# A change to a kernel

A Trainium2 kernel in raw Bass. Each change is traced through the code before it is run; then its result is given, and at the end why.

## The inputs

From the reference program:

~~~python
kernel_name = 'mk_adj_resnorm_d4_adj_64_8d98d6'
~~~

The reference program's inputs, by name, type and shape:

~~~text
x: float32 [16, 1024, 64]
adj: int32 [16, 1024, 1024]
L0_gnn_W: float32 [64, 64]
L0_gnn_a: float32 [128]
L1_gnn_W: float32 [64, 64]
L1_gnn_a: float32 [128, 1]
L1_gnn_bias: float32 [1, 64]
L2_gnn_Wq: float32 [64, 512]
L2_gnn_bq: float32 [512]
L2_gnn_Wk: float32 [64, 512]
L2_gnn_bk: float32 [512]
L2_gnn_Wv: float32 [64, 512]
L2_gnn_bv: float32 [512]
L2_gnn_edge_bias: float32 [5, 8]
L2_gnn_Wp: float32 [512, 64]
L2_gnn_bp: float32 [64]
L3_gnn_lin_w: float32 [64, 64]
L3_gnn_lin_b: float32 [64]
L3_gnn_W_w: float32 [64, 128]
L3_gnn_a: float32 [64, 1]
~~~

## The kernel

This version passes the check below. Parts that the changes do not touch are left out, as marked.

~~~python
from contextlib import ExitStack
import concourse.bass as bass
from concourse import mybir
F32 = mybir.dt.float32
F32R = mybir.dt.float32r
BF16 = mybir.dt.bfloat16
I32 = mybir.dt.int32
ALU = mybir.AluOpType
ACT = mybir.ActivationFunctionType
AX = mybir.AxisListType
P = 128
B, N, F = 16, 1024, 64
NT = N // P
H, HP = 8, 4
TYPES = 5
HALF = N // 2
MASKED = -9.0e15
CODE = 2.0 ** -100
ALPHA = (0.2, 0.1, 0.2)
GAIN = tuple((1.0 - a) / a for a in ALPHA)
EPS = 1e-5
TILES2 = H * NT
STEPS2 = HP * NT
QUADS = STEPS2 // 2
MOVED = QUADS - 1
LAG = 5
# ... lines 27 to 32 stand in the diff
def extra_use(s):
    pair, t = divmod(s, NT)
    if t == 6 and pair:
        return ("heads", pair - 1)
    if pair + 1 < HP:
        return {3: ("q", 2 * pair + 2), 4: ("q", 2 * pair + 3), 5: ("vw", pair + 1)}.get(t)
    return None
def in_quad(n):
    s, h = divmod(n, 2)
    k, half = divmod(s, 2)
    return k, half, h, k < MOVED
def moved_before(k):
    return len(range(k % 4, k, 4))
MOVES = tuple(len(range(r, MOVED, 4)) for r in range(4))
def ahead_uses():
    uses = []
    for layer in range(2):
        uses += [("column", 1), ("values", 1)] if layer else []
        uses += [("a", layer * NT + t) for t in range(NT)]
        uses += [("outA", layer), ("xTa", layer)]
    return uses + [("q", 0), ("q", 1), ("vw", 0)]
def layer2_uses(tail):
    uses = [("tile3", 0)] if tail else []
    for s in range(STEPS2):
        if extra_use(s):
            uses.append(extra_use(s))
        if tail and s == 1:
            uses.append(("out3", 0))
        uses += [("tile", n) for n in (2 * s, 2 * s + 1) if not in_quad(n)[3]]
    return uses + [("heads", HP - 1)]
def numbered(uses):
    return {name: n for n, name in enumerate(uses)}
FIRST = numbered(ahead_uses() + layer2_uses(False))
BODY = numbered([("xT2", 0), ("v3", 0)] + ahead_uses() + layer2_uses(True))
# ... lines 67 to 72 left out
def side_work(u, ahead):
    act = dve = pe = 0.0
    T, kk = divmod(u, 16)
    act += {2: 1.0}.get(u, 0.0) + (1.3 if T and kk == 4 else 0.0) + (0.6 if T == NT // 2 + 1 and kk == 2 else 0.0)
    dve += {3: 1.2}.get(u, 0.0) + (1.6 if T and kk == 3 else 0.0) + (1.2 if T and kk == 6 else 0.0)
    pe += {0: 0.4, 3: 0.4}.get(kk, 0.0) + (1.0 if T and kk == 14 else 0.0)
# ... lines 79 to 81 left out
    if layer < 2:
        tiles = v < 4 * NT
        act += (1.1 if v % 4 == 2 and tiles else 0.0) + (1.3 if v % 4 == 0 and 4 <= v <= 4 * NT else 0.0)
        act += {28: 0.6, 43: 0.6, 47: 0.6, 55: 1.0 + 2.0 * layer}.get(v, 0.0)
        dve += (1.2 if v % 4 == 1 and 5 <= v <= 4 * NT + 1 else 0.0) + (1.3 if v % 4 == 3 and tiles else 0.0)
        dve += {46: 3.4, 48: 4.0, 51: 0.8 + 0.8 * layer}.get(v, 0.0)
        pe += (0.9 if v % 4 == 0 and tiles else 0.0) + {17: 1.8, 25: 1.8, 33: 1.8, 41: 1.8, 44: 1.0, 53: 1.0}.get(v, 0.0)
    act += {58: 1.0, 62: 0.8, SPAN + 59: 1.0, SPAN + 63: 1.0}.get(u, 0.0)
    dve += {59: 1.2, SPAN + 56: 1.2, SPAN + 60: 1.2, SPAN + 64: 1.2}.get(u, 0.0)
    dve += 1.2 if u % 10 == 3 and u < 80 else 0.0
    pe += {56: 1.8, 60: 1.8, SPAN + 57: 1.1, SPAN + 58: 1.8, SPAN + 61: 1.1, SPAN + 64: 1.1}.get(u, 0.0)
# ... lines 93 to 109 left out
def build(nc, x, xT, adj, W0, W0T, a0T, W1, W1T, a1T, bias1, WqT, bq, WkT, bk, WvT, bv, edge_bias, Wp, bp,
          lin_w, lin_wT, lin_b, W_wT, a3, out):
    with ExitStack() as ctx:
        def sb(name, shape, dt=F32):
            return ctx.enter_context(nc.sbuf_tensor(name, shape, dt))
        def sem(name):
            return ctx.enter_context(nc.semaphore(name))
        psum = ctx.enter_context(nc.psum_tensor("psum", [P, 8, HALF], F32))
        def banks(first):
            return psum[:, first:first + 2, :].rearrange("p a b -> p (a b)")
# ... lines 120 to 200 left out
        def quad_of(first):
            return work[:, first:first + 4, :].rearrange("p a b -> p (a b)")
        blocks = [quad_of(8), quad_of(12)]
        quadT = [quad_of(4), quad_of(16), spare[:]]
# ... lines 205 to 218 left out
        s_setup = sem("s_setup")
        s_vec = sem("s_vec")
        s_typed = sem("s_typed")
        s_pool = sem("s_pool")
        s_xin = sem("s_xin")
        s_xin_free = sem("s_xin_free")
        s_adj = [sem(f"s_adj{i}") for i in range(2)]
        s_adj_free = sem("s_adj_free")
        s_mask_next = sem("s_mask_next")
        s_first_mask = sem("s_first_mask")
        s_mask = sem("s_mask")
        s_top = sem("s_top")
        s_top_all = sem("s_top_all")
        s_flag = sem("s_flag")
        s_turned = sem("s_turned")
        s_turn_free = sem("s_turn_free")
        s_hi_a = sem("s_hi_a")
        s_relu_a = sem("s_relu_a")
        s_probs_a = sem("s_probs_a")
        s_blocks_a = sem("s_blocks_a")
        s_moved_a = sem("s_moved_a")
        s_pv_a = sem("s_pv_a")
        s_copied_a = sem("s_copied_a")
        s_min_a = sem("s_min_a")
        s_elu_a = sem("s_elu_a")
        s_var_a = sem("s_var_a")
        s_rstd_a = sem("s_rstd_a")
        s_xn_a = sem("s_xn_a")
        s_xTa = sem("s_xTa")
        s_column0 = sem("s_column0")
        s_column0_read = sem("s_column0_read")
        s_values0 = sem("s_values0")
        s_values0_read = sem("s_values0_read")
        s_beta = sem("s_beta")
        s_beta4 = sem("s_beta4")
        s_scores = sem("s_scores")
        s_relu = sem("s_relu")
        s_leaky = sem("s_leaky")
# ... lines 257 to 262 stand in the diff
        s_acc = sem("s_acc")
        s_accA = sem("s_accA")
        s_var2 = sem("s_var2")
        s_rstd2 = sem("s_rstd2")
        s_xn2 = sem("s_xn2")
        s_side = sem("s_side")
        s_side_act = sem("s_side_act")
        s_side_dve = sem("s_side_dve")
        s_ucol_dve = sem("s_ucol_dve")
        s_ring_act = sem("s_ring_act")
        s_ring_dve = sem("s_ring_dve")
        s_ring_free = sem("s_ring_free")
        s_top3 = sem("s_top3")
        s_probs3 = sem("s_probs3")
        s_blocks3 = sem("s_blocks3")
        s_moved3 = sem("s_moved3")
        s_pv3 = sem("s_pv3")
        s_copied3 = sem("s_copied3")
        s_min3 = sem("s_min3")
        s_elu3 = sem("s_elu3")
        s_var3 = sem("s_var3")
        s_rstd3 = sem("s_rstd3")
        s_xn3 = sem("s_xn3")
        s_store = sem("s_store")
        SETUP = 19
        FROM_ONE = (s_turn_free, s_turned, s_ring_free, s_store)
        ONE = 1
        first = (FIRST, 0)
        def body(g):
            return (BODY, len(FIRST) + g * len(BODY))
        last = (LAST, len(FIRST) + (B - 1) * len(BODY))
        def fill(eng, it, name):
            eng.wait_ge(s_turn_free, ONE + it[1] + it[0][name])
        def filled(eng, it, name):
            eng.wait_ge(s_turned, ONE + it[1] + it[0][name] + 1)
        def in_sbuf(eng, it, name):
            eng.wait_ge(s_turn_free, ONE + it[1] + it[0][name] + 1)
        block = ctx.enter_context(nc.Block())
        loads = []
        @block.sync
        def _(sp):
            def load(dst, src):
                loads.append(1)
                with nc.allow_non_contiguous_dma(reason="small constants"):
                    sp.dma_start(dst, src).then_inc(s_load, 16)
            def ready(sem_, value):
                if not isinstance(value, int):
                    value = sp.to_reg(value)
                    sp.wait_ge(s_setup, SETUP)
                sp.wait_ge(sem_, value)
            def load_x(g):
                sp.dma_start(x_in[:], x[bass.ds(g, 1)].rearrange("a (t p) f -> p (a t) f", p=P)).then_inc(s_xin, 16)
                sp.dma_start(xT_in, xT[bass.ds(g, 1)].rearrange("a f n -> f (a n)")).then_inc(s_xin, 16)
            def load_adj(g, t):
                sp.dma_start(adj_in[:, t % 2, :],
                             adj[bass.ds(g, 1), t * P:(t + 1) * P, :].rearrange("a p j -> p (a j)")).then_inc(s_adj[t % 2], 16)
            def next_adj(g, t):
# ... lines 320 to 328 stand in the diff
            def move_quads(g, more, tail):
                ready(s_moved_a, (g * NT + NT) * MOVE_DONE)
                if more:
                    ready(s_xin_free, g + 1)
                    load_x(g + 1)
                    next_adj(g + 1, 0)
                    next_adj(g + 1, 1)
                for k in range(MOVED):
                    ready(s_blocks, g * 4 * MOVED + 4 * k + 4)
                    if k >= 3:
                        ready(s_pv, g * QUADS + k - 2)
                    if k == 0 and tail is not None:
                        ready(s_pv3, tail * NT + NT)
# ... lines 342 to 348 stand in the diff
            def move_pair(g, m):
                ready(s_blocks_a, g * 2 * NT + 2 * m + 2)
                if m or not_first(g):
                    ready(s_pv_a, g * NT + m)
                move(pairA_T.rearrange("p (a y) -> p a y", a=4), blocksA[m % 2], s_moved_a)
            def move_tile(g, T):
                ready(s_blocks3, g * (NT - 1) + T + 1)
                if T:
                    ready(s_pv3, g * NT + T)
                move(tile3T.rearrange("p (a y) -> p a y", a=4), blocks3, s_moved3)
            def copy_mask():
                sp.dma_start(mask[:], mask_next[:]).then_inc(s_mask, 16)
            def layer3(g):
                move_pair(g + 1, 0)
                move_pair(g + 1, 1)
                move_tile(g, 0)
                move_pair(g + 1, 2)
                move_pair(g + 1, 3)
                move_tile(g, 1)
                move_tile(g, 2)
                move_tile(g, 3)
                move_pair(g + 1, 4)
                move_pair(g + 1, 5)
                move_tile(g, 4)
                move_pair(g + 1, 6)
                move_pair(g + 1, 7)
                move_tile(g, 5)
                move_tile(g, 6)
                ready(s_ring_free, ONE + g * GROUPS + GROUPS - 15)
                copy_mask()
            def store(g):
                ready(s_xn3, g * 2 + 2)
                sp.dma_start(out[bass.ds(g, 1)].rearrange("a (t p) f -> p (a t) f", p=P), yout[:]).then_inc(s_store, 16)
            load(WS[:, 0, 0:F], W0)
# ... lines 383 to 415 left out
            with sp.Fori(0, B - 2) as g:
                layer3(g)
                move_quads(g + 1, True, g)
            layer3(B - 2)
            move_quads(B - 1, False, B - 2)
            for T in range(NT - 1):
                move_tile(B - 1, T)
            store(B - 1)
            sp.wait_ge(s_store, ONE + 16 * B)
        LOADED = 16 * len(loads)
        @block.tensor
        def _(pe):
# ... lines 428 to 443 left out
            pe.wait_ge(s_setup, SETUP)
            pe.wait_ge(s_const, 6)
            def both_ready(free, sem_, value):
                if not isinstance(value, int):
                    free, value = pe.to_reg(free), pe.to_reg(value)
                    pe.wait_ge(s_setup, SETUP)
                pe.wait_ge(s_turn_free, free)
                pe.wait_ge(sem_, value)
            def turn_rows(src, width=P):
                for t in range(NT):
                    mm = pe.transpose(turn[0:width, t * P:(t + 1) * P], src(t), ident[:])
                return mm
            def from_xT(dst, weights, src=xTa):
                for c in range(2):
                    mm = pe.matmul(dst[:, c * HALF:(c + 1) * HALF], weights, src[:, c * HALF:(c + 1) * HALF],
# ... lines 459 to 466 left out
            def make_values(dst, src, w):
                for j in range(NT):
                    mm = pe.matmul(dst[:, j * P:j * P + w.shape[1]], src[:, j * P:(j + 1) * P], w, start=True, stop=True)
# ... lines 470 to 510 left out
            def pv_pair(g, m):
# ... lines 512 to 518 left out
                pe.wait_ge(s_moved_a, (g * NT + m + 1) * MOVE_DONE)
                src = pairA_T.rearrange("p (a b t i) -> p b a t i", a=4, t=2, i=32)
                cols = slice(HALF + p % 2 * 2 * P, HALF + p % 2 * 2 * P + 2 * P)
                for j in range(NT):
                    half = slice(F * (j % 2), F * (j % 2) + F)
                    dst = outT[half, cols].rearrange("p (t a i) -> p a t i", t=2, a=4)
                    mm = pe.matmul(dst, values[layer][:, j, :], src[:, j, :, :, :], start=(j < 2), stop=(j >= NT - 2))
# ... lines 526 to 566 left out
            def slot_free(g, n, tail):
                if n >= 2:
                    pe.wait_ge(s_leaky, g * TILES2 + n - 1)
                elif tail is not None:
                    pe.wait_ge(s_probs3, tail * NT + NT - 1 + n)
            def scores(g, it, n, tail):
                slot = score[n % 2]
                s, h = divmod(n, 2)
                pair, t = divmod(s, NT)
                rows_ = slice(t * P, (t + 1) * P)
                if n == 0:
                    pe.wait_ge(s_mask, g * 16 + 16)
                if t == 0:
                    in_sbuf(pe, it, ("q", 2 * pair + h))
                slot_free(g, n, tail)
                for c in range(2):
                    cols = slice(c * HALF, (c + 1) * HALF)
                    pe.matmul(slot[:, cols], ident_b[:], mask[:, t, cols], start=True, stop=False)
                for k, left in enumerate((q_hi[:, pair % 2, h, rows_], q_lo[:, pair % 2, h, rows_])):
                    for c in range(2):
                        cols = slice(c * HALF, (c + 1) * HALF)
                        mm = pe.matmul(slot[:, cols], left, x_split[:, cols], start=False, stop=(k == 1))
                mm.then_inc(s_scores, 1)
            def turn_tile(g, it, n):
                fill(pe, it, ("tile", n))
                pe.wait_ge(s_probs, g * TILES2 + n + 1)
                turned(turn_rows(lambda t: probs[n % 4][:, t * P:(t + 1) * P]))
            def pv_quad(g, it, k, part_, tail):
                pair, tt = divmod(k, 4)
                if part_ == 0:
                    if tt == 0:
                        in_sbuf(pe, it, ("vw", pair))
                    if tt % 2 == 0 and pair:
                        pe.wait_ge(s_copied, g * 2 * HP + 2 * pair - (tt == 0))
                    if k == 0 and tail is not None:
# ... lines 602 to 608 stand in the diff
                    for h in range(2):
                        dst = outT[F * h:F * h + F, cols].rearrange("p (t a i) -> p a t i", t=2, a=4)
                        mm = pe.matmul(dst, vw[:, pair % 2, j, F * h:F * h + F],
                                       src[:, j, :, h, :].rearrange("p a (t i) -> p a t i", t=2),
                                       start=(j == 0), stop=(j == NT - 1))
                if part_ == 1:
                    mm.then_inc(s_pv, 1)
            def pv_last(it, half):
                in_sbuf(pe, it, ("tile", TILES2 - 3 + 2 * half))
                src = last_rows[half].rearrange("p (b a h i) -> p b a h i", a=4, h=2, i=32)
                cols = slice((NT - 2 + half) * P, (NT - 1 + half) * P)
                for j in range(NT):
                    for h in range(2):
                        mm = pe.matmul(outT[F * h:F * h + F, cols], vw[:, (HP - 1) % 2, j, F * h:F * h + F],
                                       src[:, j, :, h, :], start=(j == 0), stop=(j == NT - 1))
                if half == 1:
                    mm.then_inc(s_pv, 1)
            def turn_heads(g, it, pair):
                fill(pe, it, ("heads", pair))
                pe.wait_ge(s_copied, g * 2 * HP + 2 * pair + 2)
                turned(turn_rows(lambda t: heads_T[:, t * P:(t + 1) * P]))
            def layer2(g, it, tail):
                scores(g, it, 0, tail)
                if tail is not None:
                    turn_tile3(tail, it)
                scores(g, it, 1, tail)
                for s in range(STEPS2 - 1):
                    n = 2 * s
                    extra = extra_use(s)
                    scores(g, it, n + 2, tail)
                    if extra:
                        if extra[0] == "heads":
                            turn_heads(g, it, extra[1])
                        elif extra[0] == "q":
                            make_q(g, it, extra[1])
                        else:
                            make_vw(g, it, extra[1])
                    if tail is not None and s == 0:
                        in_sbuf(pe, it, ("tile3", 0))
                        pv_tile(tail, NT - 1)
                    if tail is not None and s == 1:
                        turn_out3(tail, it)
                    if s >= LAG:
                        pv_quad(g, it, (s - LAG) // 2, (s - LAG) % 2, tail)
                    if not in_quad(n)[3]:
                        turn_tile(g, it, n)
                    scores(g, it, n + 3, tail)
                    if not in_quad(n)[3]:
                        turn_tile(g, it, n + 1)
                pv_quad(g, it, MOVED - 2, 0, tail)
                turn_tile(g, it, TILES2 - 2)
                pv_quad(g, it, MOVED - 2, 1, tail)
                turn_tile(g, it, TILES2 - 1)
                pv_last(it, 0)
                pv_quad(g, it, MOVED - 1, 0, tail)
                pv_quad(g, it, MOVED - 1, 1, tail)
                pv_last(it, 1)
                turn_heads(g, it, HP - 1)
# ... lines 667 to 670 left out
            def pv_tile(g, T):
# ... lines 672 to 675 left out
                src = tile3T.rearrange("p (a b i) -> p b a i", a=4, i=32)
                for j in range(NT):
                    half = slice(F * (j % 2), F * (j % 2) + F)
                    dst = outT[half, T % 4 * P:(T % 4 + 1) * P].rearrange("p (a i) -> p a i", a=4)
                    mm = pe.matmul(dst, values[3][:, j, :], src[:, j, :, :], start=(j < 2), stop=(j >= NT - 2))
                mm.then_inc(s_pv3, 1)
# ... lines 682 to 685 left out
            def layer3(g, it, more):
                pe.wait_ge(s_leaky, g * TILES2 + TILES2)
                if more:
# ... lines 689 to 696 left out
                if more:
                    pe.wait_ge(s_values0_read, g + 2)
                from_xT(score[0], G_of(0)).then_inc(s_side, 1)
                if more:
# ... lines 701 to 704 left out
                for u in range(GROUPS):
# ... lines 706 to 733 left out
                    if T and kk == 14:
                        pe.wait_ge(s_moved3, (g * (NT - 1) + T) * MOVE_DONE)
                        pv_tile(g, T - 1)
                    if more:
                        ahead(g + 1, it, u)
            first_products(0)
            for u in range(GROUPS):
                ahead(0, first, u)
            layer2(0, first, None)
            with pe.Fori(0, B - 1) as g:
                layer3(g, body(g), True)
                layer2(g + 1, body(g), g)
            layer3(B - 1, last, False)
            turn_tile3(B - 1, last)
            in_sbuf(pe, last, ("tile3", 0))
            pv_tile(B - 1, NT - 1)
            turn_out3(B - 1, last)
        @block.scalar
        def _(act):
# ... lines 753 to 760 left out
            def values_copy(g, it, layer):
# ... lines 762 to 765 left out
                parts = (turn if layer else score[0]).rearrange("p (j c) -> p j c", c=P)
                act.activation(values[layer], parts[:, :, 0:F], ACT.Copy)
                act.activation(sbias[:].unsqueeze(2), parts[:, :, F:F + 1], ACT.Copy, scale=GAIN[layer])\
# ... lines 769 to 798 left out
            def q_high(it, h, count):
                filled(act, it, ("q", h))
                act.activation(q_hi[:, h // 2 % 2, h % 2, :], turn, ACT.Identity, bias=q_bias[:, h:h + 1])\
                   .then_inc(count, 1)
# ... lines 803 to 833 left out
            def relu(g, n):
# ... lines 835 to 838 left out
                if n >= 4:
                    act.wait_ge(s_blocks, g * 4 * MOVED + n - 3)
# ... lines 841 to 849 left out
            def copy_out(g, pair, c):
                if pair and c == 0:
                    act.wait_ge(s_acc, g * HP + pair + 1)
                act.wait_ge(s_pv, g * QUADS + 4 * pair + 2 * c + 2)
                cols = slice(c * HALF, (c + 1) * HALF)
                act.activation(heads_T[:, cols], outT[:, cols], ACT.Copy).then_inc(s_copied, 1)
            def layer2(g, it, tail):
                vw_copy(it, 0)
                if tail is not None:
                    exp3(tail, NT - 1)
                relu(g, 0)
                relu(g, 1)
                for s in range(STEPS2):
                    pair, t = divmod(s, NT)
                    n = 2 * s
                    more = s + 1 < STEPS2
                    extra = extra_use(s)
                    exps(g, n)
                    if more:
                        relu(g, n + 2)
                    if extra and extra[0] == "q":
                        q_high(it, extra[1], s_hi)
                    if extra and extra[0] == "vw":
                        vw_copy(it, extra[1])
                    exps(g, n + 1)
                    if more:
                        relu(g, n + 3)
                    if tail is not None and s == 0:
                        copy_out3(tail, 1)
                    if tail is not None and s == 4:
                        elu3(tail)
                    if t == 1 and pair:
                        copy_out(g, pair - 1, 0)
                    if t == 5 and pair:
                        copy_out(g, pair - 1, 1)
                copy_out(g, HP - 1, 0)
                copy_out(g, HP - 1, 1)
# ... lines 887 to 892 left out
            def copy_out3(g, c):
                if c == 0:
                    act.wait_ge(s_store, ONE + g * 16)
                act.wait_ge(s_pv3, g * NT + 4 * c + 4)
# ... lines 897 to 900 left out
            def layer3(g, it, more):
                if more:
# ... lines 903 to 909 left out
                src = score[0].rearrange("p (a b) -> p a b", b=32)
                act.activation(ucol[0:F, :, :], src[0:F, :, 0:16], ACT.Copy, scale=mag[0:F, 0:1]).then_inc(s_side_act, 1)
# ... lines 912 to 916 left out
                for u in range(GROUPS):
# ... lines 918 to 922 left out
                    for q in act_units(u, more):
# ... lines 924 to 929 left out
                    if more:
                        ahead(g + 1, it, u)
            column_high(0, first, 0)
            values_copy(0, first, 0)
            for u in range(GROUPS):
                ahead(0, first, u)
            layer2(0, first, None)
            with act.Fori(0, B - 1) as g:
                layer3(g, body(g), True)
                layer2(g + 1, body(g), g)
            layer3(B - 1, last, False)
            exp3(B - 1, NT - 1)
            copy_out3(B - 1, 1)
            elu3(B - 1)
        @block.vector
        def _(dve):
# ... lines 946 to 950 left out
            def ready(sem_, value):
                if not isinstance(value, int):
                    value = dve.to_reg(value)
                    dve.wait_ge(s_setup, SETUP)
                dve.wait_ge(sem_, value)
            setup_count = [0]
            def done(ins):
                setup_count[0] += 1
                ins.then_inc(s_setup, 1)
# ... lines 960 to 965 left out
            for l in range(2):
                done(dve.tensor_copy(WS[:, l, F:F + 1], psum[0:F, 0, 2 * l:2 * l + 1]))
                done(dve.tensor_copy(WD[:, l, :], psum[0:F, 0, 2 * l + 1:2 * l + 2].to_broadcast([F, P])))
            aq = psum[:, 1, :].rearrange("p (h f) -> p h f", h=H)
            for k in range(2):
                done(dve.tensor_scalar(Aq[:, :, k, :], aq, F ** -0.5, None, ALU.mult))
            done(dve.tensor_copy(Cv[:].rearrange("p a b -> p (a b)"), psum[:, 2, :]))
            link(dve.tensor_scalar(q_bias[:], psum[:, 5, 0:H], F ** -0.5, None, ALU.mult))
            done(dve.tensor_tensor(bp_b[:], bp_b[:], psum[:, 6, 0:F], ALU.add))
            link(dve.tensor_scalar(cbeta[:], psum[0:F + 1, 3, 0:H], GAIN[2] * F ** -0.5, None, ALU.mult))
            done(dve.scalar_tensor_tensor(out=cbeta[F:F + 1, :], in0=eb[F:F + 1, 1, :], scalar=GAIN[2],
                                          in1=cbeta[F:F + 1, :], op0=ALU.mult, op1=ALU.add))
            for s in range(2):
                for k in range(2):
                    done(dve.tensor_copy(G[:, s, k, :], psum[0:F + 1, 4, s * F:(s + 1) * F]))
            link(dve.tensor_tensor(delta[:], eb[:], eb[:, 1:2, :].to_broadcast([P, TYPES, H]), ALU.subtract))
            done(dve.tensor_scalar(delta[:], delta[:], GAIN[2], None, ALU.mult))
# ... lines 983 to 985 left out
            done(dve.scalar_tensor_tensor(out=mag[:], in0=a3_s[:], scalar=1.0 - ALPHA[2], in1=sgn[:], op0=ALU.mult,
                                          op1=ALU.mult))
            done(dve.tensor_copy(pick[0:F, 15:16], sgn[0:F, :]))
            done(dve.tensor_copy(pick[F:P, 31:32], sgn[F:P, :]))
            done(dve.tensor_scalar(lin3[0:F, :], sgn[0:F, 0:1].to_broadcast([F, P]),
                                   ALPHA[2] / (1.0 - ALPHA[2]), None, ALU.mult))
            done(dve.memset(neg_half[:], -0.5))
            assert setup_count[0] == SETUP, setup_count
            SETUP_STEPS = chain[0]
            dve.wait_ge(s_setup, SETUP)
# ... lines 996 to 1020 left out
            def blocks_a(g, m):
                if m % 2 == 0 and (m >= 4 or not_first(g)):
                    dve.wait_ge(s_moved_a, (g * NT + m // 2 - 1) * MOVE_DONE)
                dve.wait_ge(s_probs_a, g * 2 * NT + m + 1)
                dst = blocksA[m // 2 % 2].rearrange("p (c b t i) -> p c b t i", c=4, t=2, i=32)
                dve.transpose(dst[:, :, :, m % 2, :], by_part(probsA))\
                   .then_inc(s_blocks_a, 1)
            def single_out(it, name, y, low, sums, bias, res, done):
                single_read(it, name, y, sums)
                in_sbuf(dve, it, name)
                single_elu(y, low, bias, res, done)
# ... lines 1032 to 1036 left out
            def single_elu(y, low, bias, res, done):
                link(dve.tensor_tensor(y, y, rinv[:, 0:NT].unsqueeze(2).to_broadcast([P, NT, F]), ALU.mult))
                if bias is not None:
                    link(dve.tensor_tensor(y, y, bias[:].unsqueeze(1).to_broadcast([P, NT, F]), ALU.add))
                dve.tensor_scalar(low, y, 0.0, None, ALU.min).then_inc(done, 1)
# ... lines 1042 to 1059 left out
            def scaled_to(places, centred, done):
                for half in (slice(0, NT // 2), slice(NT // 2, NT)):
                    for dst in places:
                        ins = dve.tensor_tensor(dst[:, half, :], centred[:, half, :],
                                                rstd[:, half].unsqueeze(2).to_broadcast([P, NT // 2, F]), ALU.mult)
                    ins.then_inc(done, 1)
# ... lines 1066 to 1097 left out
                    dve.wait_ge(s_hi_a, g * HIS_A + 3)
                    dve.tensor_tensor(x_split[F:P, :], turn[F:P, :], x_split[F:P, :].bitcast(F32), ALU.subtract)\
                       .then_inc(s_turn_free, 1)
                if u == SPAN + 60:
                    q_low(it, 0, g)
                if u == SPAN + 64:
                    q_low(it, 1, g)
                if u % 10 == 3 and u < 80:
                    if u == 3:
                        dve.wait_ge(s_mask_next, g + 1)
                    top_of(u // 10)
                if u == 81:
                    dve.tensor_reduce(top_code[:, 0:1], top_codes[:], AX.X, ALU.max).then_inc(s_top, 1)
            def leaky(g, n, flagged):
                if not flagged:
                    ready(s_relu, g * TILES2 + n + 1)
                    dve.tensor_tensor_reduce(probs[n % 4], score[n % 2], probs[n % 4], -ALPHA[2], 3.0e38, ALU.add,
                                             ALU.min, least[:, n % 4:n % 4 + 1]).then_inc(s_leaky, 1)
                    return
                s, h = divmod(n, 2)
                pair, t = divmod(s, NT)
                head = 2 * pair + h
                scaled = probs[n % 4]
                ready(s_relu, g * TILES2 + n + 1)
                typed(dve.tensor_scalar(scaled, score[n % 2], GAIN[2], beta4[:, t, head:head + 1], ALU.mult, ALU.add))
                for k in range(2, TYPES):
                    for cols in (slice(0, HALF), slice(HALF, N)):
                        typed(dve.tensor_scalar(part, mask[:, t, cols], k * CODE, delta[:, k, head:head + 1],
                                                ALU.is_equal, ALU.mult))
                        typed(dve.tensor_tensor(scaled[:, cols], scaled[:, cols], part, ALU.add))
                typed(dve.scalar_tensor_tensor(out=scaled, in0=scaled, scalar=ALPHA[2], in1=scaled, op0=ALU.mult,
                                               op1=ALU.max))
                dve.tensor_tensor_reduce(scaled, scaled, scaled, -0.5 / GAIN[2], 3.0e38, ALU.add, ALU.min,
                                         least[:, n % 4:n % 4 + 1]).then_inc(s_leaky, 1)
# ... lines 1132 to 1139 stand in the diff
                    dve.transpose(dst[:, :, :, h, half, :], by_part(probs[n % 4]))\
                       .then_inc(s_blocks, 1)
                    return
                if h == 0 and half == 0:
                    dve.wait_ge(s_mask_next, g + 2)
                if h == 0 and half == 1:
                    dve.wait_ge(s_pv, g * QUADS + MOVED - 2)
                filled(dve, it, ("tile", n))
                dst = last_rows[half].rearrange("p (b a h i) -> p b a h i", a=4, h=2, i=32)
                dve.tensor_copy(dst[:, :, :, h, :], turn.rearrange("p (b a i) -> p b a i", a=4, i=32))\
                   .then_inc(s_turn_free, 1)
            def pair_times(by):
                dve.tensor_tensor(z2.rearrange("p t h f -> p (t h) f"),
                                  turn.rearrange("p (t f) -> p t f", f=F),
                                  by[:].unsqueeze(2).to_broadcast([P, 2 * NT, F]), ALU.mult).then_inc(s_turn_free, 1)
            def pair_out(g, it, pair):
                link(dve.reciprocal(rinv[:], rowsum[:, pair % 2, :]))
                if pair:
                    dve.wait_ge(s_acc, g * HP + pair + 1)
                filled(dve, it, ("heads", pair))
                pair_times(rinv)
            def layer2(g, it, flagged, tail):
                if tail is not None:
                    top_tile3(tail, NT - 1)
                leaky(g, 0, flagged)
                if tail is not None:
                    copy_tile3(it)
                leaky(g, 1, flagged)
                for s in range(STEPS2):
                    n = 2 * s
                    more = s + 1 < STEPS2
                    extra = extra_use(s)
                    if extra and extra[0] == "heads":
                        pair_out(g, it, extra[1])
                    if more:
                        leaky(g, n + 2, flagged)
                    if extra and extra[0] == "q":
                        q_low(it, extra[1], g)
                    turn_tile(g, it, n)
                    if more:
                        leaky(g, n + 3, flagged)
                    turn_tile(g, it, n + 1)
                    if tail is not None:
                        if s == 2:
                            out3_read(it)
                        if s == 3:
                            out3_elu(it)
                        if s == 5:
                            norm3_stats(tail)
                        if s == 6:
                            norm3_rest()
                        if s == 8:
                            final3(tail)
            def either_layer2(g, it, tail):
# ... lines 1194 to 1196 left out
                with dve.If(top_type > 1):
                    typed_base[:] = [g * TYPED, 0]
                    layer2(g, it, True, tail)
                    assert typed_base[1] == TYPED, typed_base
                with dve.Else():
                    chain[0] = links
                    layer2(g, it, False, tail)
# ... lines 1204 to 1208 left out
            def blocks_tile3(g, T):
                if T:
                    dve.wait_ge(s_moved3, (g * (NT - 1) + T) * MOVE_DONE)
# ... lines 1212 to 1227 left out
            def norm3_rest():
                norm_rest(yout[:], zb3, s_var3)
            def final3(g):
                dve.wait_ge(s_rstd3, g + 1)
                scaled_to((yout[:],), zb3, s_xn3)
            def layer3(g, it, more):
                link(dve.reciprocal(rinv[:], rowsum[:, (HP - 1) % 2, :]))
                dve.wait_ge(s_acc, g * HP + HP)
# ... lines 1236 to 1243 left out
                if more:
# ... lines 1245 to 1250 left out
                for u in range(GROUPS):
# ... lines 1252 to 1257 left out
                    for q in [q for q in range(4) if q not in act_units(u, more)]:
# ... lines 1259 to 1264 left out
                    if more:
                        ahead(g + 1, it, u)
            LINKS_A, LINKS_2, LINKS_2N, LINKS_3, LINKS_T = 15, HP - 1, 6, NT, 7
# ... lines 1268 to 1270 left out
            column_low(first, 0, 0)
            for u in range(GROUPS):
                ahead(0, first, u)
            either_layer2(0, first, None)
            assert chain[0] == LINKS_A + LINKS_2, chain
            with dve.Fori(0, B - 1) as g:
                chain[:] = [0, g * BODY_LINKS + FIRST_LINKS]
                layer3(g, body(g), True)
                either_layer2(g + 1, body(g), g)
                assert chain[0] == BODY_LINKS, chain
            chain[:] = [0, (B - 1) * BODY_LINKS + FIRST_LINKS]
            layer3(B - 1, last, False)
            top_tile3(B - 1, NT - 1)
# ... lines 1284 to 1286 left out
            norm3_stats(B - 1)
            norm3_rest()
            final3(B - 1)
        @block.gpsimd
        def _(pool):
# ... lines 1292 to 1306 left out
            pool.wait_ge(s_setup, SETUP)
            def convert(k, base, t):
                arrived = pool.to_reg((k * (NT // 2) + t // 2 + 1) * 16)
                before = pool.to_reg(base + 2 * t) if t else None
                pool.wait_ge(s_setup, SETUP)
                pool.wait_ge(s_adj[t % 2], arrived)
                if t:
                    pool.wait_ge(s_pool, before)
                pool.tensor_scalar(mask_next[:, t, :], adj_in[:, t % 2, :], float(TYPES - 1), CODE, ALU.min, ALU.mult)\
                    .then_inc(s_pool, 1)
                pool.tensor_scalar(no_edge[:], adj_in[:, t % 2, :], 0.0, MASKED, ALU.is_le, ALU.mult)\
                    .then_inc(s_adj_free, 1)
                pool.wait_ge(s_adj_free, k * NT + t + 1)
                pool.tensor_tensor(mask_next[:, t, :], mask_next[:, t, :], no_edge[:], ALU.add).then_inc(
                    s_mask_next if t == NT - 1 else s_pool, 1)
            def largest(g):
                at = pool.to_reg(g + 1)
                pool.wait_ge(s_setup, SETUP)
                pool.wait_ge(s_top, at)
                pool.partition_all_reduce(top_code[:, 1:2], top_code[:, 0:1], P, bass.bass_isa.ReduceOp.max)\
                    .then_inc(s_top_all, 1)
                pool.wait_ge(s_setup, SETUP)
                pool.wait_ge(s_top_all, at)
                pool.tensor_scalar(flag[:], top_code[:, 1:2], 0.0, 1.0 / CODE, ALU.max, ALU.mult)\
                    .then_inc(s_flag, 1)
            def inverse_deviation(var, done, count):
                pool.wait_ge(var, count)
                pool.tensor_tensor(rstd[:], rstd[:], neg_half[:], ALU.pow).then_inc(done, 1)
            CONV = 2 * NT - 1
            def add_pair(g, it, pair):
                for k in range(2):
                    if k == 0:
                        in_sbuf(pool, it, ("heads", pair))
                        pool.wait_ge(s_acc, g * HP + pair + 1)
                    else:
                        pool.wait_ge(s_accA, g * (HP - 1) + pair + 1)
                    pool.tensor_tensor(acc[:], acc[:], z2[:, :, k, :], ALU.add).then_inc(
                        s_accA if k == 0 else s_acc, 1)
            def ahead(g):
# ... lines 1346 to 1377 stand in the diff
        'edge_bias', 'Wp', 'bp', 'lin_w', 'lin_wT', 'lin_b', 'W_wT', 'a3']
def kernel(x, adj, L0_gnn_W, L0_gnn_a, L1_gnn_W, L1_gnn_a, L1_gnn_bias, L2_gnn_Wq, L2_gnn_bq, L2_gnn_Wk, L2_gnn_bk,
           L2_gnn_Wv, L2_gnn_bv, L2_gnn_edge_bias, L2_gnn_Wp, L2_gnn_bp, L3_gnn_lin_w, L3_gnn_lin_b, L3_gnn_W_w,
           L3_gnn_a):
    import numpy as np
    import concourse.bacc as bacc
    from concourse.bass_utils import run_bass_kernel_spmd
    def t(a):
        return np.ascontiguousarray(np.asarray(a).T)
    x = np.asarray(x)
    data = dict(
        x=x, xT=np.ascontiguousarray(x.transpose(0, 2, 1)), adj=adj,
        W0=L0_gnn_W, W0T=t(L0_gnn_W), a0T=t(np.asarray(L0_gnn_a).reshape(2, F)),
        W1=L1_gnn_W, W1T=t(L1_gnn_W), a1T=t(np.asarray(L1_gnn_a).reshape(2, F)), bias1=L1_gnn_bias,
        WqT=t(L2_gnn_Wq), bq=L2_gnn_bq, WkT=t(L2_gnn_Wk), bk=L2_gnn_bk, WvT=t(L2_gnn_Wv), bv=L2_gnn_bv,
        edge_bias=L2_gnn_edge_bias, Wp=L2_gnn_Wp, bp=L2_gnn_bp,
        lin_w=L3_gnn_lin_w, lin_wT=t(L3_gnn_lin_w), lin_b=L3_gnn_lin_b, W_wT=t(L3_gnn_W_w), a3=L3_gnn_a)
    nc = bacc.Bacc("TRN2", target_bir_lowering=False, num_devices=1, dynamic_dma_scratch_size=1024)
    arrays, args = {}, []
    for name in _INS:
        a = np.ascontiguousarray(data[name])
        arrays[f"in_{name}"] = a
        args.append(nc.dram_tensor(f"in_{name}", a.shape, mybir.dt.from_np(a.dtype), kind="ExternalInput").ap())
    args.append(nc.dram_tensor("out", (B, N, F), F32, kind="ExternalOutput").ap())
    build(nc, *args)
    r = run_bass_kernel_spmd(nc, [arrays], core_ids=[0])
    return r.results[0]["out"]
~~~

## The check

Each version is built for the chip and then run in the instruction-level simulator with its race detector on. The run must end, and the outputs must be finite and agree with the reference within bounds. A version can fail by a data race, a semaphore race, a deadlock, NaN or inf, wrong values, a read of memory that it has not written, or a refusal by the build. The simulator fills memory that was never written with NaN and refuses most reads of bytes that still belong to an earlier tile.

## Change 1, to the kernel above

~~~diff
--- before.py
+++ after.py
@@ -27,6 +27,8 @@
 GROUPS = NT * 16
 KEEP = 16
 MOVE_DONE = 16 * 16
+SP_DONE = 12 * 16
+REST_DONE = 4 * 16
 SPAN = 63
 HIS_A = 5
 HIS = H - 2 + 1
@@ -257,6 +259,7 @@
         s_probs = sem("s_probs")
         s_blocks = sem("s_blocks")
         s_moved = [sem(f"s_quad_moved{i}") for i in range(4)]
+        s_moved_rest = [sem(f"s_quad_moved_rest{i}") for i in range(4)]
         s_pv = sem("s_pv")
         s_copied = sem("s_copied")
         s_hi = sem("s_hi")
@@ -320,9 +323,9 @@
                 ready(s_adj_free, g * NT + t - 1)
                 load_adj(g, t)
             ADJ_AFTER = {2: (2,), 3: (3,), 4: (4,), 8: (5,), 10: (6,), 11: (7,)}
-            def move(dst, src, done):
+            def move(dst, src, done, turns=4):
                 parts = src.rearrange("p (c y) -> p c y", c=4)
-                for turn_ in range(4):
+                for turn_ in range(turns):
                     for a in range(4):
                         c = (a + turn_) % 4
                         sp.dma_start(dst[32 * c:32 * c + 32, a, :], parts[32 * a:32 * a + 32, c, :]).then_inc(done, 16)
@@ -342,7 +345,7 @@
                     dst = quadT[k % 3].rearrange("p (a y) -> p a y", a=4)
                     if k == 4 and tail is not None:
                         store(tail)
-                    move(dst, blocks[k % 2], s_moved[k % 4])
+                    move(dst, blocks[k % 2], s_moved[k % 4], 3)
                     if more:
                         for t in ADJ_AFTER.get(k, ()):
                             next_adj(g + 1, t)
@@ -602,7 +605,8 @@
                         pe.wait_ge(s_copied3, tail * 2 + 2)
                     if k == 2:
                         pe.wait_ge(s_beta4, g + 1)
-                    pe.wait_ge(s_moved[k % 4], g * (MOVES[k % 4] * MOVE_DONE) + (moved_before(k) + 1) * MOVE_DONE)
+                    pe.wait_ge(s_moved[k % 4], g * (MOVES[k % 4] * SP_DONE) + (moved_before(k) + 1) * SP_DONE)
+                    pe.wait_ge(s_moved_rest[k % 4], g * (MOVES[k % 4] * REST_DONE) + (moved_before(k) + 1) * REST_DONE)
                 src = quadT[k % 3].rearrange("p (a b h x) -> p b a h x", a=4, h=2, x=F)
                 cols = slice(2 * tt * P, 2 * tt * P + 2 * P)
                 for j in range(part_ * NT // 2, (part_ + 1) * NT // 2):
@@ -1132,8 +1136,9 @@
             def turn_tile(g, it, n):
                 k, half, h, moved = in_quad(n)
                 if moved and k >= 2 and half == 0 and h == 0:
-                    dve.wait_ge(s_moved[(k - 2) % 4],
-                                g * (MOVES[(k - 2) % 4] * MOVE_DONE) + (moved_before(k - 2) + 1) * MOVE_DONE)
+                    r, count = (k - 2) % 4, moved_before(k - 2) + 1
+                    dve.wait_ge(s_moved[r], g * (MOVES[r] * SP_DONE) + count * SP_DONE)
+                    dve.wait_ge(s_moved_rest[r], g * (MOVES[r] * REST_DONE) + count * REST_DONE)
                 if moved:
                     dve.wait_ge(s_probs, g * TILES2 + n + 1)
                     dst = blocks[k % 2].rearrange("p (c b h t i) -> p c b h t i", c=4, h=2, t=2, i=32)
@@ -1346,32 +1351,51 @@
                 inverse_deviation(s_var_a, s_rstd_a, g * 2 + 1)
                 largest(g)
                 inverse_deviation(s_var_a, s_rstd_a, g * 2 + 2)
-            def layer2(g, it, more):
+            def move_rest(g, k, tail):
+                filled_ = pool.to_reg(g * 4 * MOVED + 4 * k + 4)
+                free = pool.to_reg(g * QUADS + k - 2) if k >= 3 else None
+                before = None if tail is None else pool.to_reg({0: tail * NT + NT}.get(k, 1))
+                pool.wait_ge(s_setup, SETUP)
+                pool.wait_ge(s_blocks, filled_)
+                if free is not None:
+                    pool.wait_ge(s_pv, free)
+                if k == 0 and tail is not None:
+                    pool.wait_ge(s_pv3, before)
+                pool.wait_ge(s_setup, SETUP)
+                to = quadT[k % 3].rearrange("p (a y) -> p a y", a=4)
+                parts = blocks[k % 2].rearrange("p (c y) -> p c y", c=4)
+                for a in range(4):
+                    c = (a + 3) % 4
+                    pool.dma_start(to[32 * c:32 * c + 32, a, :], parts[32 * a:32 * a + 32, c, :])\
+                        .then_inc(s_moved_rest[k % 4], 16)
+            CONVERTED_AFTER = {0: 0, 1: 1, 4: 2, 5: 3, 6: 4, 9: 5, 11: 6, 13: 7}
+            def layer2(g, it, more, tail):
                 pool.wait_ge(s_xn_a, g * 4 + 4)
                 pool.tensor_tensor(acc[:], xdup[:, :, 0, :], bp_b[:].unsqueeze(1).to_broadcast([P, NT, F]), ALU.add)\
                     .then_inc(s_acc, 1)
-                for pair in range(HP):
-                    if more:
-                        if pair == 0:
-                            copied = pool.to_reg(g * 16 + 16)
-                            pool.wait_ge(s_setup, SETUP)
-                            pool.wait_ge(s_mask, copied)
-                        for t in ((0, 1, 2), (3, 4, 5), (6, 7), ())[pair]:
-                            convert(g + 1, g * CONV + 3, t)
-                    if pair + 1 < HP:
-                        add_pair(g, it, pair)
+                if more:
+                    copied = pool.to_reg(g * 16 + 16)
+                    pool.wait_ge(s_setup, SETUP)
+                    pool.wait_ge(s_mask, copied)
+                for k in range(MOVED):
+                    move_rest(g, k, tail)
+                    if k % 4 == 3 and k > 4:
+                        add_pair(g, it, k // 4 - 1)
+                    if more and k in CONVERTED_AFTER:
+                        convert(g + 1, g * CONV + 3, CONVERTED_AFTER[k])
+                add_pair(g, it, HP - 2)
             ahead(0)
-            layer2(0, first, True)
+            layer2(0, first, True, None)
             with pool.Fori(0, B - 2) as g:
                 inverse_deviation(s_var2, s_rstd2, g + 1)
                 ahead(g + 1)
                 inverse_deviation(s_var3, s_rstd3, g + 1)
-                layer2(g + 1, body(g), True)
+                layer2(g + 1, body(g), True, g)
             inverse_deviation(s_var2, s_rstd2, B - 1)
             ahead(B - 1)
             inverse_deviation(s_var3, s_rstd3, B - 1)
             pool.sem_inc(s_mask_next, 1)
-            layer2(B - 1, body(B - 2), False)
+            layer2(B - 1, body(B - 2), False, B - 2)
             inverse_deviation(s_var2, s_rstd2, B)
             inverse_deviation(s_var3, s_rstd3, B)
 _INS = ['x', 'xT', 'adj', 'W0', 'W0T', 'a0T', 'W1', 'W1T', 'a1T', 'bias1', 'WqT', 'bq', 'WkT', 'bk', 'WvT', 'bv',
~~~

### Trace

1. The hunks, in diff order:
   - Constants: `SP_DONE = 192`, `REST_DONE = 64`.
   - Semaphores: four new `s_moved_rest[i]`.
   - `move` takes `turns=4`; `move_quads` passes 3, so SP issues 12 of the 16 sub-block DMAs of a quad on `s_moved[k % 4]`.
   - `pv_quad` on PE waits for `s_moved` in units of 192 and `s_moved_rest` in units of 64.
   - `turn_tile` on DVE waits for both before refilling `blocks[k % 2]`.
   - Pool gains `move_rest` (the fourth turn, 4 DMAs). `layer2` is reordered: converts come after chosen k, `add_pair` after k = 7, k = 11 and the end. Its callers pass `tail`.

2. Do the two halves of a quad move cover it once? SP takes `c = (a + turn_) % 4` for turns 0, 1, 2; Pool takes `c = (a + 3) % 4`. For a = 0..3 Pool writes c = 3, 0, 1, 2, pairs that SP does not touch. The operands are 32-partition SBUF slices with the partition in dim 0, plain copies without transpose. The Trainium skill's DMA page lists plain copies issued from GpSimd as software-generated DMAs, so the engine is legal. The pieces are disjoint and complete.

3. Counts. STEPS2 = 32, QUADS = 16, MOVED = 15, so MOVES = (4, 4, 4, 3). For k = 0, `moved_before` = 0: the waits are g·768 + 192 and g·256 + 64. For k = 14, residue 2, `moved_before` = 3: 4·192 and 4·64. SP posts 12·16 and Pool 4·16 per quad. The sums agree with the constants.

4. Can increments of quad k+4 meet a wait meant for quad k on `s_moved_rest[k % 4]`? `move_rest(k+4)` first waits for `s_pv` at g·16 + k + 2, so quads 0..k+1 are done, and PE had waited for the full count of k. DVE's wait for the rest of k is made at quad k+2, whose `s_blocks` increments precede those of k+4. This closes.

5. Destination reuse: `quadT[k % 3]` was last read by quad k−3. `if k >= 3 else None` gives a wait for g·QUADS + k − 2, i.e. quads 0..k−3. For k = 0 with a tail, `s_pv3` at tail·8 + 8 protects the tile of layer 3. For k = 1, 2 Pool's program order follows that wait. Pool lacks SP's `ready(s_moved_a, ...)`, but `s_blocks` comes from DVE after `s_probs`, which follows PE's scores, and those follow PE's `pv_pair`, which waits for `s_moved_a`. The ordering is transitive.

6. Can the adjacency loads and converts block each other? SP loads t = 2 after its k = 2 and needs `s_adj_free` 8·batch + 1, the convert of t = 0, which Pool makes after k = 0. Load 4 after SP's k = 4 needs convert 2 (Pool after 4, using load 2). Load 5 after k = 8 needs convert 3 (after 5). Load 6 after 10 needs convert 4 (after 6). Load 7 after 11 needs convert 5 (after 9, using load 5). Convert 7 after 13 uses load 7 and raises `s_mask_next`, for which DVE waits at s = 30; Pool's k = 13 needs DVE only up to s = 27. No cycle.

7. `add_pair(0)` after k = 7: DVE's `pair_out` for pair 0 stands at s = 14 before the `turn_tile` calls that fill k = 7 (s = 14, 15). ACT's `copy_out(g, 1, 0)` at s = 17 waits for the resulting `s_acc`. `add_pair(1)` after k = 11 matches s = 22, 23; ACT needs it at s = 25. `add_pair(2)` after k = 14 comes before ACT's final `copy_out(g, 3, 0)`. No cycle here.

8. In batch 0 the calls are `ahead(0)` then `layer2(0, first, True, None)`. Pool reaches `move_rest(0)` after `s_xn_a`, the accumulator start and `s_mask`. All of these come from before layer 2's quads, so DVE's wait at s = 4 (k = 2, rest of k = 0) can be met. Batch 0 goes through on the printed waits.

9. What stands on Pool before `move_rest(0)` in batch 1? The loop reads:
   `inverse_deviation(s_var2, s_rstd2, g + 1)`, `ahead(g + 1)`, `inverse_deviation(s_var3, s_rstd3, g + 1)`, `layer2(g + 1, body(g), True, g)`.
   The third call does `pool.wait_ge(var, count)`, that is `s_var3 >= 1` in the trip g = 0. Who raises `s_var3`? `norm3_rest` calls `norm_rest(yout[:], zb3, s_var3)`. In the loop it is called from DVE's `layer2(g + 1, ..., tail = g)`, under `if s == 6`, with `norm3_stats(tail)` at s = 5. So the variance of batch 0's layer 3 appears only after DVE has gone through steps 0..5 of batch 1's layer 2.

10. Does DVE need Pool's DMAs before s = 6? At s = 4, n = 8: `in_quad(8)` gives k = 2, half = 0, h = 0, moved. The new lines set r = 0, count = 1 and wait for `s_moved_rest[0]` at g·(4·64) + 64. For batch 1 that is 256 + 64 = 320. Batch 0 leaves 4 quads of residue 0 (k = 0, 4, 8, 12), 4·64 = 256. The remaining 64 come only from `move_rest(1, 0, 0)`, after Pool's `s_var3` wait.

11. Could an offset in `s_var3` open the wait? The counts are one per batch: `final3(g)` waits for `s_rstd3` at g + 1, and the last call is `inverse_deviation(s_var3, s_rstd3, B)` matched to `final3(B - 1)`. `FROM_ONE` holds only `s_turn_free, s_turned, s_ring_free, s_store`. In the first trip no `norm3_rest` has run: batch 0's `layer2` has tail None. So `s_var3` is 0 and the wait asks for 1. The body of `norm_rest` is left out, but both its call and `norm3_stats` are beyond s = 4.

12. The cycle: Pool waits for `s_var3` from DVE at s = 5 or 6; DVE waits at s = 4 for `s_moved_rest[0]` from Pool after that wait. PE likewise reaches `pv_quad(0)` at s = 5 and stalls. Either branch of `either_layer2` runs the same `turn_tile`. In the earlier code Pool owed DVE nothing in these steps, since SP alone moved the quads. No schedule avoids the cycle.

13. Other places: software-generated DMAs now use the scratch set by `dynamic_dma_scratch_size=1024`. Each DMA covers 32 partitions with one run each, two data pairs per engine by the DMA page's rule for k, four DMAs per quad. That is small, though the Trainium skill does not say how a scratch of 1024 is checked; the risk of a refusal remains minor.

14. Weighing: copies, counts, reuse and the convert schedule hold. The Pool order in the loop, `s_var3` before the first `move_rest` of the next batch, makes a certain wait cycle in batch 1. The forecast is a deadlock, ahead of a small chance of a build refusal over the Pool DMA scratch.

Verdict before the run: it deadlocks (chance of passing: 3 in 100).

### Result

The version deadlocked.

~~~text
DeadlockException: Deadlock detected!
simulate(): machine quiescent with 38 timeline(s) still parked — deadlock:
  Core 0: PL waits for DVE, DVE waits for PL.
  The program has branches, so an instruction said to be still to come may never run.
  Core 0: PL is stuck at I-20780 (TensorTensor, kernel.py:1339): s_var3 (Sem176) is 0 and must be 
~~~

## Trying a fix

Step 12 found this fault. The message has `PL` parked at `kernel.py:1339`, a `TensorTensor`, with `s_var3` at 0; the required value is cut off. This fits the `pow` in `inverse_deviation(s_var3, s_rstd3, g + 1)` at g = 0, which asks for 1 before batch 1's `move_rest`.

~~~diff
--- before.py
+++ after.py
@@ -1369,9 +1369,7 @@
                     pool.dma_start(to[32 * c:32 * c + 32, a, :], parts[32 * a:32 * a + 32, c, :])\
                         .then_inc(s_moved_rest[k % 4], 16)
-            CONVERTED_AFTER = {0: 0, 1: 1, 4: 2, 5: 3, 6: 4, 9: 5, 11: 6, 13: 7}
+            CONVERTED_AFTER = {1: 0, 2: 1, 4: 2, 5: 3, 6: 4, 9: 5, 11: 6, 13: 7}
             def layer2(g, it, more, tail):
                 pool.wait_ge(s_xn_a, g * 4 + 4)
-                pool.tensor_tensor(acc[:], xdup[:, :, 0, :], bp_b[:].unsqueeze(1).to_broadcast([P, NT, F]), ALU.add)\
-                    .then_inc(s_acc, 1)
                 if more:
                     copied = pool.to_reg(g * 16 + 16)
@@ -1380,4 +1378,9 @@
                 for k in range(MOVED):
                     move_rest(g, k, tail)
+                    if k == 1:
+                        if tail is not None:
+                            inverse_deviation(s_var3, s_rstd3, tail + 1)
+                        pool.tensor_tensor(acc[:], xdup[:, :, 0, :], bp_b[:].unsqueeze(1).to_broadcast([P, NT, F]), ALU.add)\
+                            .then_inc(s_acc, 1)
                     if k % 4 == 3 and k > 4:
                         add_pair(g, it, k // 4 - 1)
@@ -1390,9 +1393,7 @@
                 inverse_deviation(s_var2, s_rstd2, g + 1)
                 ahead(g + 1)
-                inverse_deviation(s_var3, s_rstd3, g + 1)
                 layer2(g + 1, body(g), True, g)
             inverse_deviation(s_var2, s_rstd2, B - 1)
             ahead(B - 1)
-            inverse_deviation(s_var3, s_rstd3, B - 1)
             pool.sem_inc(s_mask_next, 1)
             layer2(B - 1, body(B - 2), False, B - 2)
~~~

DVE needs the rest of quads 0 and 1 before `norm3_rest` at s = 6, and the rest of quad 2 only at s = 8. Pool now issues the first two, then serves `s_var3`, then quad 2, so the cycle opens. The accumulator start and the converts still follow `s_var3`, as in the passing kernel. A race of the two early moves with left-out code, or a fault further on, remains possible; a pass is more likely. Chance of passing: 77 in 100.

The patched version passed the check.

The run confirms that serving `s_var3` inside Pool's `layer2` opens the cycle; the patched version was not run on a chip. All moves of the change stay. The patch cures the fault, but also puts the `acc` start behind `move_rest` of k = 1 and moves converts 0 and 1 from k = 0 and 1 to k = 1 and 2, in batch 0 too. The cycle did not call for those hunks, and no run tested one alone.

## Why change 1 failed

The deciding fact is the order of the waits in the code, since each engine executes its own waits in program order. The same `s_var3` wait stands in the passing kernel. There SP alone moved the quads, so no quad move that DVE waited for stood behind it. A chip would hang too by these waits; not run.

The trace in hindsight. The forecast of a deadlock was right, and by the real cause. Steps 9 to 12 decided it, and they hold.



Step 11 rested on the left-out body of `norm_rest`; the run settles that no offset opens the wait. Step 5 rested partly on left-out lines, since the calls of `pv_pair` are not printed. The build was not refused over step 13's scratch doubt. The patched version keeps the same moves and counts, so those raise no fault in the check; its converts 0 and 1 come one quad later, so its pass does not test their first places.

To carry over. When work, such as part of a data move, is handed to another engine, list the waits already standing ahead of it in that engine's program, and check that none needs a signal that comes, directly or through other engines, only after that work is done.
